# Attention stage, GpSimd gather stream: a small scratch buffer and filler work between the indirect row gathers

A Trainium2 kernel in raw Bass, reviewed for correctness before it was run.

## The reference

~~~python
import numpy as np
import jax
import jax.numpy as jnp
def _softmax(x, axis=-1):
    return jax.nn.softmax(x, axis=axis)
def _gelu(x):
    return jax.nn.gelu(x, approximate=True)
def _silu(x):
    return jax.nn.silu(x)
def _sigmoid(x):
    return jax.nn.sigmoid(x)
def _layernorm(x, axis=-1, eps=1e-05):
    m = jnp.mean(x, axis=axis, keepdims=True)
    v = jnp.var(x, axis=axis, keepdims=True)
    return (x - m) / jnp.sqrt(v + eps)
def _scatter_add(tgt, idx, src, axis=0):
    return tgt.at[idx].add(src)
def _segment_sum(src, seg, n):
    return jax.ops.segment_sum(src, seg, n)
kernel_name = 'mk_audio_tower_d1_tok_audfeat256_r4_81ca60'
def setup_inputs(seed: int=0):
    np.random.seed(seed)
    _w = jnp.asarray
    def _rec_inputs():
        import jax
        import jax.numpy as jnp
        _rk = jax.random.key(seed)
        x = 7.22013e-05 + 1.00017 * jax.random.normal(jax.random.fold_in(_rk, 1), (16, 750, 64), jnp.float32)
        return x
    x = _rec_inputs()
    def _L0_tok_setup():
        import jax, jax.numpy as jnp
        import numpy as np
        B, T, D = (8, 1024, 64)
        N_RECUR = 2
        TW = 15
        STRIDE = 2
        key = jax.random.key(seed)
        ks = jax.random.split(key, 8)
        glorot = (2.0 / (D + D)) ** 0.5
        X = jax.random.normal(ks[0], (B, T, D), dtype=jnp.float32)
        W_in = jax.random.normal(ks[1], (N_RECUR, D, D), dtype=jnp.float32) * glorot
        b_in = jax.random.normal(ks[2], (N_RECUR, D), dtype=jnp.float32) * 0.05
        W_out = jax.random.normal(ks[3], (N_RECUR, D, D), dtype=jnp.float32) * glorot
        b_out = jax.random.normal(ks[4], (N_RECUR, D), dtype=jnp.float32) * 0.05
        core_diag = jnp.ones((D,), dtype=jnp.float32)
        conv_filter = jax.random.normal(ks[5], (TW,), dtype=jnp.float32) * (2.0 / (TW + 1)) ** 0.5
        return {'X': X, 'W_in': W_in, 'b_in': b_in, 'W_out': W_out, 'b_out': b_out, 'core_diag': core_diag, 'conv_filter': conv_filter, 'stride': STRIDE}
    _L0_tok_all = _L0_tok_setup()
    _L0_tok_in = {k: v for k, v in _L0_tok_all.items() if k in ('W_in', 'b_in', 'W_out', 'b_out', 'core_diag', 'conv_filter')}
    del _L0_tok_all
    def _L0_attn_setup():
        import jax, jax.numpy as jnp
        import numpy as np
        B, S, D = (32, 512, 64)
        LN_EPS = 1e-05
        def layer_norm(x, g, b):
            mu = jnp.mean(x, axis=-1, keepdims=True)
            var = jnp.mean(jnp.square(x - mu), axis=-1, keepdims=True)
            return (x - mu) * jax.lax.rsqrt(var + LN_EPS) * g + b
        def gru_scan(x, w_ih, w_hh, b_ih, b_hh):
            H = w_hh.shape[1]
            xp = jnp.einsum('bsd,hd->bsh', x, w_ih) + b_ih
            xp = jnp.swapaxes(xp, 0, 1)
            h0 = jnp.zeros((x.shape[0], H), x.dtype)
            def step(h, xt):
                gh = h @ w_hh.T + b_hh
                r = jax.nn.sigmoid(xt[:, :H] + gh[:, :H])
                z = jax.nn.sigmoid(xt[:, H:2 * H] + gh[:, H:2 * H])
                n = jnp.tanh(xt[:, 2 * H:] + r * gh[:, 2 * H:])
                h_new = (1.0 - z) * n + z * h
                return (h_new, h_new)
            _, ys = jax.lax.scan(step, h0, xp)
            return jnp.swapaxes(ys, 0, 1)
        key = jax.random.key(seed)
        ks = jax.random.split(key, 16)
        s = 1.0 / np.sqrt(D)
        u = lambda k, shape: jax.random.uniform(k, shape, jnp.float32, -s, s)
        return {'x': jax.random.normal(ks[0], (B, S, D), jnp.float32), 'ln_g': jnp.ones((D,), jnp.float32), 'ln_b': jnp.zeros((D,), jnp.float32), 'fwd_w_ih': u(ks[1], (3 * D, D)), 'fwd_w_hh': u(ks[2], (3 * D, D)), 'fwd_b_ih': u(ks[3], (3 * D,)), 'fwd_b_hh': u(ks[4], (3 * D,)), 'rev_w_ih': u(ks[5], (3 * D, D)), 'rev_w_hh': u(ks[6], (3 * D, D)), 'rev_b_ih': u(ks[7], (3 * D,)), 'rev_b_hh': u(ks[8], (3 * D,)), 'gate_w': u(ks[9], (D, 2 * D)), 'gate_b': u(ks[10], (D,)), 'out_w': u(ks[11], (D, D)), 'out_b': u(ks[12], (D,))}
    _L0_attn_all = _L0_attn_setup()
    _L0_attn_in = {k: v for k, v in _L0_attn_all.items() if k in ('ln_g', 'ln_b', 'fwd_w_ih', 'fwd_w_hh', 'fwd_b_ih', 'fwd_b_hh', 'rev_w_ih', 'rev_w_hh', 'rev_b_ih', 'rev_b_hh', 'gate_w', 'gate_b', 'out_w', 'out_b')}
    del _L0_attn_all
    def _L0_ffn_setup():
        import jax, jax.numpy as jnp
        import numpy as np
        DIM = 64
        HEADS = 8
        NUM_KEYS = 64
        NUM_KV = NUM_KEYS ** 2
        PK_TOPK = 16
        FINAL_TOPK = 16
        DIM_KEY = DIM // 2
        P = 2
        def _pk(x, Wq_pk, pk_keys):
            b, n, _ = x.shape
            q = (x @ Wq_pk).reshape(b, n, P, HEADS, DIM_KEY).transpose(2, 0, 1, 3, 4)
            sim = jnp.einsum('pbnhd,pkhd->pbnhk', q, pk_keys)
            scores, idx = jax.lax.top_k(sim, PK_TOPK)
            idx0 = idx[0]
            idx1 = idx[1] * NUM_KEYS
            index = (idx0[..., :, None] + idx1[..., None, :]).reshape(b, n, HEADS, PK_TOPK * PK_TOPK)
            score = (scores[0][..., :, None] + scores[1][..., None, :]).reshape(b, n, HEADS, PK_TOPK * PK_TOPK)
            final_scores, pk_idx = jax.lax.top_k(score, FINAL_TOPK)
            final_indices = jnp.take_along_axis(index, pk_idx, axis=-1)
            final_scores = jax.nn.softmax(final_scores, axis=-1)
            return (final_scores, final_indices)
        key = jax.random.key(seed)
        ks = jax.random.split(key, 7)
        b, n = (2, 256)
        std = 0.02
        x = jax.random.normal(ks[0], (b, n, DIM), dtype=jnp.float32)
        Wq_pk = jax.random.normal(ks[1], (DIM, P * HEADS * DIM_KEY), dtype=jnp.float32) * std
        pk_keys = jax.random.normal(ks[2], (P, NUM_KEYS, HEADS, DIM_KEY), dtype=jnp.float32) * std
        Wq = jax.random.normal(ks[3], (DIM, HEADS * DIM), dtype=jnp.float32) * std
        keys_table = jax.random.normal(ks[4], (NUM_KV * HEADS, DIM), dtype=jnp.float32) * std
        values_table = jax.random.normal(ks[5], (NUM_KV * HEADS, DIM), dtype=jnp.float32) * std
        Wo = jax.random.normal(ks[6], (DIM * HEADS, DIM), dtype=jnp.float32) * std
        return {'x': x, 'Wq_pk': Wq_pk, 'pk_keys': pk_keys, 'Wq': Wq, 'keys_table': keys_table, 'values_table': values_table, 'Wo': Wo}
    _L0_ffn_all = _L0_ffn_setup()
    _L0_ffn_in = {k: v for k, v in _L0_ffn_all.items() if k in ('Wq_pk', 'pk_keys', 'Wq', 'keys_table', 'values_table', 'Wo')}
    del _L0_ffn_all
    return {'x': x, 'L0_tok_W_in': _L0_tok_in['W_in'], 'L0_tok_b_in': _L0_tok_in['b_in'], 'L0_tok_W_out': _L0_tok_in['W_out'], 'L0_tok_b_out': _L0_tok_in['b_out'], 'L0_tok_core_diag': _L0_tok_in['core_diag'], 'L0_tok_conv_filter': _L0_tok_in['conv_filter'], 'L0_attn_ln_g': _L0_attn_in['ln_g'], 'L0_attn_ln_b': _L0_attn_in['ln_b'], 'L0_attn_fwd_w_ih': _L0_attn_in['fwd_w_ih'], 'L0_attn_fwd_w_hh': _L0_attn_in['fwd_w_hh'], 'L0_attn_fwd_b_ih': _L0_attn_in['fwd_b_ih'], 'L0_attn_fwd_b_hh': _L0_attn_in['fwd_b_hh'], 'L0_attn_rev_w_ih': _L0_attn_in['rev_w_ih'], 'L0_attn_rev_w_hh': _L0_attn_in['rev_w_hh'], 'L0_attn_rev_b_ih': _L0_attn_in['rev_b_ih'], 'L0_attn_rev_b_hh': _L0_attn_in['rev_b_hh'], 'L0_attn_gate_w': _L0_attn_in['gate_w'], 'L0_attn_gate_b': _L0_attn_in['gate_b'], 'L0_attn_out_w': _L0_attn_in['out_w'], 'L0_attn_out_b': _L0_attn_in['out_b'], 'L0_ffn_Wq_pk': _L0_ffn_in['Wq_pk'], 'L0_ffn_pk_keys': _L0_ffn_in['pk_keys'], 'L0_ffn_Wq': _L0_ffn_in['Wq'], 'L0_ffn_keys_table': _L0_ffn_in['keys_table'], 'L0_ffn_values_table': _L0_ffn_in['values_table'], 'L0_ffn_Wo': _L0_ffn_in['Wo']}
def reference(x, L0_tok_W_in, L0_tok_b_in, L0_tok_W_out, L0_tok_b_out, L0_tok_core_diag, L0_tok_conv_filter, L0_attn_ln_g, L0_attn_ln_b, L0_attn_fwd_w_ih, L0_attn_fwd_w_hh, L0_attn_fwd_b_ih, L0_attn_fwd_b_hh, L0_attn_rev_w_ih, L0_attn_rev_w_hh, L0_attn_rev_b_ih, L0_attn_rev_b_hh, L0_attn_gate_w, L0_attn_gate_b, L0_attn_out_w, L0_attn_out_b, L0_ffn_Wq_pk, L0_ffn_pk_keys, L0_ffn_Wq, L0_ffn_keys_table, L0_ffn_values_table, L0_ffn_Wo):
    import jax
    import jax.numpy as jnp
    def _L0_tok_ref(X, W_in, b_in, W_out, b_out, core_diag, conv_filter, stride):
        import jax, jax.numpy as jnp
        import numpy as np
        B, T, D = (8, 1024, 64)
        N_RECUR = 2
        TW = 15
        STRIDE = 2
        out = X
        for i in range(W_in.shape[0]):
            out = jnp.tanh(out @ W_in[i] + b_in[i])
        out = jnp.abs(core_diag)[None, None, :] * out * out
        n = W_out.shape[0]
        for i in range(n):
            out = jnp.tanh(out @ W_out[n - 1 - i] + b_out[n - 1 - i])
        tw = conv_filter.shape[0]
        pad = tw // 2
        out = jnp.pad(out, ((0, 0), (pad, pad), (0, 0)))
        d = out.shape[-1]
        kernel = jnp.broadcast_to(conv_filter[:, None, None], (tw, 1, d))
        out_pool = jax.lax.conv_general_dilated(out, kernel, window_strides=(stride,), padding='VALID', dimension_numbers=('NWC', 'WIO', 'NWC'), feature_group_count=d)
        return out_pool
    def _L0_attn_ref(x, ln_g, ln_b, fwd_w_ih, fwd_w_hh, fwd_b_ih, fwd_b_hh, rev_w_ih, rev_w_hh, rev_b_ih, rev_b_hh, gate_w, gate_b, out_w, out_b):
        import jax, jax.numpy as jnp
        import numpy as np
        B, S, D = (32, 512, 64)
        LN_EPS = 1e-05
        def layer_norm(x, g, b):
            mu = jnp.mean(x, axis=-1, keepdims=True)
            var = jnp.mean(jnp.square(x - mu), axis=-1, keepdims=True)
            return (x - mu) * jax.lax.rsqrt(var + LN_EPS) * g + b
        def gru_scan(x, w_ih, w_hh, b_ih, b_hh):
            H = w_hh.shape[1]
            xp = jnp.einsum('bsd,hd->bsh', x, w_ih) + b_ih
            xp = jnp.swapaxes(xp, 0, 1)
            h0 = jnp.zeros((x.shape[0], H), x.dtype)
            def step(h, xt):
                gh = h @ w_hh.T + b_hh
                r = jax.nn.sigmoid(xt[:, :H] + gh[:, :H])
                z = jax.nn.sigmoid(xt[:, H:2 * H] + gh[:, H:2 * H])
                n = jnp.tanh(xt[:, 2 * H:] + r * gh[:, 2 * H:])
                h_new = (1.0 - z) * n + z * h
                return (h_new, h_new)
            _, ys = jax.lax.scan(step, h0, xp)
            return jnp.swapaxes(ys, 0, 1)
        residual = x
        xn = layer_norm(x, ln_g, ln_b)
        fwd_out = gru_scan(xn, fwd_w_ih, fwd_w_hh, fwd_b_ih, fwd_b_hh)
        rev_out = gru_scan(xn[:, ::-1], rev_w_ih, rev_w_hh, rev_b_ih, rev_b_hh)[:, ::-1]
        g = jax.nn.sigmoid(jnp.concatenate([fwd_out, rev_out], axis=-1) @ gate_w.T + gate_b)
        combined = g * fwd_out + (1.0 - g) * rev_out
        out = combined @ out_w.T + out_b
        return out + residual
    def _L0_ffn_ref(x, Wq_pk, pk_keys, Wq, keys_table, values_table, Wo):
        import jax, jax.numpy as jnp
        import numpy as np
        DIM = 64
        HEADS = 8
        NUM_KEYS = 64
        NUM_KV = NUM_KEYS ** 2
        PK_TOPK = 16
        FINAL_TOPK = 16
        DIM_KEY = DIM // 2
        P = 2
        def _pk(x, Wq_pk, pk_keys):
            b, n, _ = x.shape
            q = (x @ Wq_pk).reshape(b, n, P, HEADS, DIM_KEY).transpose(2, 0, 1, 3, 4)
            sim = jnp.einsum('pbnhd,pkhd->pbnhk', q, pk_keys)
            scores, idx = jax.lax.top_k(sim, PK_TOPK)
            idx0 = idx[0]
            idx1 = idx[1] * NUM_KEYS
            index = (idx0[..., :, None] + idx1[..., None, :]).reshape(b, n, HEADS, PK_TOPK * PK_TOPK)
            score = (scores[0][..., :, None] + scores[1][..., None, :]).reshape(b, n, HEADS, PK_TOPK * PK_TOPK)
            final_scores, pk_idx = jax.lax.top_k(score, FINAL_TOPK)
            final_indices = jnp.take_along_axis(index, pk_idx, axis=-1)
            final_scores = jax.nn.softmax(final_scores, axis=-1)
            return (final_scores, final_indices)
        b, n, d = x.shape
        q = (x @ Wq).reshape(b, n, HEADS, DIM) * DIM ** (-0.5)
        kv_scores, indices = _pk(x, Wq_pk, pk_keys)
        offsets = jnp.arange(HEADS, dtype=indices.dtype) * NUM_KV
        ind = indices + offsets[None, None, :, None]
        k = jnp.einsum('bnhk,bnhkd->bnhd', kv_scores, keys_table[ind])
        v = jnp.einsum('bnhk,bnhkd->bnhd', kv_scores, values_table[ind])
        sim = jnp.einsum('bihd,bjhd->bhij', q, k)
        neg = -jnp.finfo(sim.dtype).max
        causal = jnp.tril(jnp.ones((n, n), dtype=bool))
        sim = jnp.where(causal, sim, neg)
        attn = jax.nn.softmax(sim, axis=-1)
        out = jnp.einsum('bhij,bjhd->bhid', attn, v)
        out = out.transpose(0, 2, 1, 3).reshape(b, n, HEADS * DIM)
        return out @ Wo
    h = _L0_tok_ref(x, L0_tok_W_in, L0_tok_b_in, L0_tok_W_out, L0_tok_b_out, L0_tok_core_diag, L0_tok_conv_filter, 2)
    h = h + _L0_attn_ref(_layernorm(h, axis=-1), L0_attn_ln_g, L0_attn_ln_b, L0_attn_fwd_w_ih, L0_attn_fwd_w_hh, L0_attn_fwd_b_ih, L0_attn_fwd_b_hh, L0_attn_rev_w_ih, L0_attn_rev_w_hh, L0_attn_rev_b_ih, L0_attn_rev_b_hh, L0_attn_gate_w, L0_attn_gate_b, L0_attn_out_w, L0_attn_out_b)
    h = h + _L0_ffn_ref(_layernorm(h, axis=-1), L0_ffn_Wq_pk, L0_ffn_pk_keys, L0_ffn_Wq, L0_ffn_keys_table, L0_ffn_values_table, L0_ffn_Wo)
    return h
_drawn_inputs = setup_inputs
def setup_inputs(seed=0):
    import zlib
    import numpy as np
    out = dict(_drawn_inputs(seed))
    spreads = {'L0_tok_core_diag': (1.0, 0.2), 'L0_attn_ln_g': (1.0, 0.6), 'L0_attn_ln_b': (0.0, 0.558)}
    factors = {'L0_attn_fwd_w_hh': 2.907,
     'L0_attn_fwd_b_ih': 5.897,
     'L0_attn_fwd_b_hh': 8.0,
     'L0_attn_rev_w_hh': 3.361,
     'L0_attn_rev_b_ih': 4.79,
     'L0_attn_rev_b_hh': 8.0,
     'L0_attn_gate_b': 8.0,
     'L0_ffn_Wq_pk': 8.0,
     'L0_ffn_pk_keys': 8.0,
     'L0_ffn_Wq': 64.0,
     'L0_ffn_keys_table': 64.0,
     'L0_ffn_values_table': 8.0,
     'L0_ffn_Wo': 8.0}
    for name, (base, spread) in spreads.items():
        noise = np.random.default_rng([zlib.crc32(name.encode()), seed]).standard_normal(out[name].shape)
        drawn = base * np.exp(spread * noise) if base else spread * noise
        out[name] = jnp.asarray(drawn.astype(out[name].dtype))
    for name, factor in factors.items():
        out[name] = (out[name] * factor).astype(out[name].dtype)
    return out
~~~

## The kernel before

This version passed the check below.

Parts that the change does not touch are left out, as marked.

~~~python
from contextlib import ExitStack
import numpy as np
import concourse.bass as bass
from concourse import mybir
ALU = mybir.AluOpType
ACT = mybir.ActivationFunctionType
AX_X = mybir.AxisListType.X
F32 = mybir.dt.float32
U32 = mybir.dt.uint32
U16 = mybir.dt.uint16
B, T_IN, D = 16, 750, 64
TAPS, STRIDE = 15, 2
T = (T_IN - 1) // STRIDE + 1
PAD = TAPS // 2
PAIRS = B // 2
H, K, NK = 8, 16, 64
TT = 125
NT = T // TT
BLK = T_IN // TT
EPS = 1e-5
LOWEST = -3.0e38
HIGHEST = 3.0e38
HK = H * K
SEGMENTS = []
# ... lines 25 to 30 left out
CAND = sum(na * nb for _, na, nb in SEGMENTS)
GROUP = 16
RING = 3
GH = 4
DH = H - GH
CH = 2
ALLD = DH + CH
LASTC = NT - 1
GATHER_HEADS = [GH] * LASTC + [GH - CH]
TOKENS = [HK // (n * K) for n in GATHER_HEADS]
APART = [(TT - 1) // n for n in TOKENS]
PAIR_ROWS = APART[0] + 1
UNITS = [(c, range(t, min(t + GROUP, APART[c] + 1))) for c in range(NT) for t in range(0, APART[c] + 1, GROUP)]
NU = len(UNITS)
PLACES = [u % RING for u in range(NU - 1)] + [1]
REUSED = [next(d for d in range(1, NU) if PLACES[(u - d) % NU] == PLACES[u]) for u in range(NU)]
EATEN = [sum(c <= last for c, _ in UNITS) for last in range(NT)]
GATHERS = sum(len(ts) for _, ts in UNITS)
ROWS_BEFORE = [sum(len(ts) for k, ts in UNITS if k < c) for c in range(NT)]
CHUNKS = NK * NK // 128
HALF = CHUNKS // 2
CORNER = DH * HALF
STEPS = CORNER + HALF // 2
PIECE = 8
SLOTS = 4
PIECES = 4 * DH + HALF // 2
PIECE_USED = [4 * (i + 1) if i < 4 * DH else CORNER + (i - 4 * DH + 1) for i in range(PIECES)]
PARTS = 2 * DH + 2
FIRST_PACED = 54
HEADS = NT * H
LEN = 15
CODE = 2 * K
ROWCODE = GH * NK * NK
FIELDS = [
# ... lines 65 to 67 left out
EARLY = [
# ... lines 69 to 72 left out
HALVES = [("pick", CHUNKS * 128), ("moves", 16 * 128), ("drop", 2 * 128), ("ident", 128), ("place", 2 * ALLD * K)]
WIDTH = sum(w for _, w in FIELDS)
EARLY_WIDTH = sum(w for _, w in EARLY)
HALVES_WIDTH = sum(w for _, w in HALVES)
V_BTOK, V_CORE, V_LNG, V_LNB, V_FILT = 0, 4, 5, 6, 7
V_GATEB = V_FILT + TAPS
V_OUTB = V_GATEB + 1
V_EPS = V_OUTB + 1
V_SIGN = V_EPS + 1
# ... lines 82 to 87 left out
def build(nc, x, pack, early, halves, table, dense, corner, keycodes, minus, out):
    hu = nc.dram_tensor("rows_in", (2, B, D, T), F32).ap()
    with ExitStack() as ctx:
        cst = ctx.enter_context(nc.sbuf_tensor("cst", [128, WIDTH], F32))
        keymat = ctx.enter_context(nc.sbuf_tensor("keymat", [D + ALLD, 1024], F32))
        ps = ctx.enter_context(nc.psum_tensor("ps", [128, 8, 512], F32))
        col = fields(cst, FIELDS)
        with ExitStack() as until_mix:
            hist = until_mix.enter_context(nc.sbuf_tensor("hist", [128, T, B], F32))
            resall = until_mix.enter_context(nc.sbuf_tensor("resall", [128, PAIRS, T], F32))
            with ExitStack() as until_gru:
                def sb(name, shape):
                    return until_gru.enter_context(nc.sbuf_tensor(name, shape, F32))
# ... lines 101 to 110 left out
def token_mixer(nc, x, packs, csts, col, core, steps, resall, ps):
    vec = col["vecs"]
    with ExitStack() as ctx:
        def sb(name, shape):
            return [ctx.enter_context(nc.sbuf_tensor(f"{name}{u}", shape, F32)) for u in range(2)]
        def sem(name):
            return [ctx.enter_context(nc.semaphore(f"a_{name}{u}")) for u in range(2)]
# ... lines 118 to 129 left out
        s_cst, s_setup = (ctx.enter_context(nc.semaphore(n)) for n in ("a_consts_loaded", "a_setup_done"))
# ... lines 131 to 293 left out
def gru(nc, col, steps, states, ps):
    N = 2 * B
    FIRST = 8
    FILL, BUSY_FILL, IDLE_FILL = 8, 7, 11
    chunks = T // LEN
    assert chunks * LEN == T and chunks % 2 == 1
    with ExitStack() as ctx:
        def sb(name, shape, dt=F32):
            return ctx.enter_context(nc.sbuf_tensor(name, shape, dt))
        def sem(name):
            return ctx.enter_context(nc.semaphore(name))
# ... lines 305 to 323 left out
        BIAS_LINKS = 11
# ... lines 325 to 388 left out
        def _(dve):
# ... lines 390 to 432 left out
            run(dve, step)
        @block.gpsimd
        def _(pool):
            nc.gpsimd.nop().then_inc(s_kept, 2)
            def step(s, q, j, more):
                k = (q * LEN + j) % 2
                pool.wait_ge(s_st, s + 2)
                pool.sem_inc(s_passed, 1)
                nc.gpsimd.tensor_copy(states[:, bass.ds(s, 1), :].rearrange("p o b -> p (o b)"), after[:, k, 1::2]).then_inc(s_kept, 1)
            run(pool, step)
def turn_and_fold(nc, col, states, hist, keymat, ps):
    with nc.semaphore("b_key_product") as s_mm, nc.semaphore("b_copied") as s_cp, nc.Block() as block:
# ... lines 445 to 460 left out
def mix(nc, col, hist, resall, hu, ps):
    vec = col["vecs"]
    with ExitStack() as ctx:
        def sb(name, shape):
            return ctx.enter_context(nc.sbuf_tensor(name, shape, F32))
        def sem(name):
            return ctx.enter_context(nc.semaphore(name))
# ... lines 468 to 566 left out
QUARTER = 4
def by_groups(name, count, each):
    return [(f"{name}_{at}", each * QUARTER) for at in range(0, count, QUARTER)]
SLICES = [
# ... lines 571 to 579 left out
LATE = [
# ... lines 581 to 587 left out
ITEMS = [(h, c) for h in (7, 0, 1, 2, 3, 4, 5, 6) for c in range(NT)]
OLD = 5 * NT
STEP = 3.32
SIM_AT = [2 + m * 8 // 3 for m in range(len(ITEMS))]
TURN_AT = [at + 4 for at in SIM_AT]
QUERY_IN = {4: (6, 36), 6: (10, 52), 0: (26, STEPS - 3), 2: (44, STEPS - 3)}
VALUE_IN = {h: (SIM_AT[3 * k] - 2, SIM_AT[3 * k] + 3) for k, h in enumerate((7, 0, 1, 2, 3, 4, 5, 6))}
EAT_IN = [(at, at + 3) for at in (0, 5, 10, 14, 20, 27, 34, 41, 49, 56)]
FLIP_AFTER = 3
AHEAD = 4
SCORE_AT = 3
LATE_TURN_AT = 9
PART_IN = {1: (3, 9), 2: (17, 24), 3: (33, 40), 4: (42, 54), 0: (56, 62)}
# ... lines 601 to 614 left out
            open_ = [(tensor[at], at, which) for at in range(begin, end + 1) for which in whiches if at not in bank[which]]
            end += 1
        _, at, which = min(open_)
        bank[which][at] = key
        tensor[at] += cost
        return at
    score = [max(slot(0, SCORE_AT, ("score", 0), 0.87), slot(1, SCORE_AT, ("score2", 0), 0.87))]
    dve["turned", LASTC] = slot(1, LATE_TURN_AT, ("late", LASTC), 0.25) + 1
    for m, (h, c) in enumerate(ITEMS):
        at = slot(0, SIM_AT[m], ("sim", m), 0.28 + 0.2 * c)
        vector[at + 1] += 0.26 + 0.1 * c
        vector[at + 3] += 0.15
        at = slot(1, TURN_AT[m], ("turn_probs", m), 0.12 * (c + 1))
        tensor[at + 1] += 0.22 * (c + 1)
    for h in (1, 2, 3, 4, 0):
        begin, end = PART_IN[h]
        for half in range(2):
            free = [at for at in range(begin, end + 5) if at not in bank[half] and at + 1 not in bank[half]]
            at = min((at for at in free if at <= max(end, free[0])), key=lambda at: tensor[at] + 0.05 * at)
            bank[half][at] = bank[half][at + 1] = ("part", 2 * h + half)
            begin = at + 1
            tensor[at] += 0.65
            vector[at + 2] += 0.55
            vector[at + 4] += 0.55
    room = [0.0]
    for p in range(STEPS):
        room.append(room[-1] + max(STEP - vector[p], 0.0))
    spent = 0.0
    def spend(step, cost):
        for p in range(step + 1, STEPS + 1):
            room[p] = max(room[step], room[p] - cost)
    def put(key, cost, earliest):
        nonlocal spent
        spent = max(spent, room[earliest])
        dve[key] = max(p for p in range(STEPS) if room[p] <= spent + 0.5 * cost)
        spent += cost
    for name, cost in LATE:
        put((name, LASTC), cost, 0)
        here = dve[name, LASTC]
        if name == "found_b":
            slot(1, here + 1, ("rank_b", LASTC), 0.25)
        if name == "found_c":
            slot(1, here + 1, ("rank_c", LASTC), 0.15)
        if name == "index":
            assert here < LATE_TURN_AT
    spend(dve["turned", LASTC], 2.4)
    for c in range(NT):
        for name, cost in slices(c):
            earliest = {"max_0": score[c] + 2, "weights": act.get(("exp", c), 0) + 1,
                        "ready": act.get(("log", c), 0) + 1, "sums": act.get(("log", c), 0) + 1}.get(name, 0)
            put((name, c), cost, earliest)
            here = dve[name, c]
            if name == "nwhere_12" and c + 1 < NT:
                score.append(max(slot(0, here + 1, ("score", c + 1), 0.87), slot(1, here + 1, ("score2", c + 1), 0.87)))
            if name == "exponents":
                act["exp", c] = here + 1
            if name == "weights":
                act["log", c] = here + 1
            if name == "found":
                slot(1, here + 1, ("rank", c), 0.3)
            if name == "ready":
                at = slot(1, here + 1, ("turn", c), 0.36)
                dve["turned", c] = at + 1
                spend(dve["turned", c], 1.8)
            if name == "sums":
                slot(1, here + 1, ("turn", c), 0.2)
    for h in (7, 0, 1, 2, 3, 4, 5, 6):
        lightest((0,), VALUE_IN[h], ("value", h), 0.73)
    for u in range(NU):
        begin, end = EAT_IN[u]
        open_ = [(tensor[at] + (1.0 if at + 1 in bank[which] else 0.0), at, which) for at in range(begin, end + 2) for which in range(2) if at not in bank[which]]
        _, at, which = min(open_)
        bank[which][at] = ("eat", u)
        tensor[at] += 0.066 * len(UNITS[u][1])
        lightest((0, 1), (at + FLIP_AFTER, at + FLIP_AFTER + 1), ("flip", u), 0.13)
    for h in (4, 6, 0, 2):
        lightest((0,), QUERY_IN[h], ("query", h), 0.73)
    units = [{key: at for at, key in sorted(bank[which].items(), reverse=True)} for which in range(2)]
    return dve, act, units
def present(key, kind):
    name, i = key
    front = name in ("score", "score2", "rank", "turn") or name == "part" and i < 2
    if kind == "prologue":
        return front
    if name in ("rank_b", "rank_c", "late"):
        return kind != "epilogue"
    if kind == "epilogue":
        return name in ("sim", "turn_probs") and i < OLD or name == "value" and i in (7, 0, 1, 2, 3)
    if front:
        return kind != "last"
    if kind == "first":
        return not (name in ("sim", "turn_probs") and i < OLD or name == "value" and i in (7, 0, 1, 2, 3))
    return True
def ordinals(units):
    tables = []
    for first in units:
        table = {}
        for kind in ("prologue", "first", "mid", "last", "epilogue"):
            keys = [key for key, at in sorted(first.items(), key=lambda x: x[1]) if present(key, kind)]
            table[kind] = {key: i + 1 for i, key in enumerate(keys)}
        tables.append(table)
    return tables
def attention(nc, cst, keymat, halves, table, dense, corner, keycodes, minus, hu, out, ps):
    ident = cst["ident"]
    dve_at, act_at, units = places()
    order = ordinals(units)
    size = [{kind: len(table[kind]) for kind in table} for table in order]
    assert max(dve_at.values()) < STEPS and max(max(first.values()) for first in units) < STEPS - 1
    assert all(units[1]["turn", c] >= max(at for first in units for (name, u), at in first.items() if name == "eat" and UNITS[u][0] == c)
               for c in range(LASTC))
    query_order = {h: i for i, h in enumerate(sorted(range(0, H, 2), key=lambda h: units[0]["query", h]))}
    value_order = {h: i for i, h in enumerate(sorted(range(H), key=lambda h: units[0]["value", h]))}
    with ExitStack() as ctx:
        BF16 = mybir.dt.bfloat16
        def sb(name, shape, dt=F32):
            return ctx.enter_context(nc.sbuf_tensor(name, shape, dt))
        def sem(name):
            return ctx.enter_context(nc.semaphore(name))
        rows = sb("rows", [128, RING * GROUP, 2 * D])
        wmat = sb("wmat", [128, 1 + GATHERS, 32])
        summed = sb("summed", [128, 2, 2 * D])
        idxT = sb("idxT", [128, NT, PAIR_ROWS], U32)
        kvT = sb("kvT", [128, H, T])
        kvg = sb("kvg", [128, GH, T])
        vout = sb("vout", [TT, H, NT, D])
        kdup = sb("kdup", [D + ALLD, ALLD, 2, NK])
        kpart = sb("kpart", [D + ALLD, ALLD, 2, 4, NK // 2])
        parts = sb("parts", [128, 2, 2, T], BF16)
        parts_corner = sb("parts_corner", [128, 2, CH * TT], BF16)
        left = sb("left", [128, 2, T])
        dtab = sb("dtab", [128, SLOTS, PIECE * 128])
        half = sb("half", [128, HALVES_WIDTH], BF16)
        ex = sb("ex", [128, 2, 2, 2 * CH * TT])
        w = sb("w", [128, 2, 2, 2 * CH * TT])
        u_front, u_dense = sb("u_front", [D + ALLD, T]), sb("u_dense", [D + ALLD, T])
        h_now = sb("h_now", [128, T])
        rank_front, rank_dense = sb("rank_front", [128, DH * T], BF16), sb("rank_dense", [128, DH * T + CH * TT], BF16)
        sc = sb("sc", [TT, 16, NK])
        top = sb("top", [TT, 16, K])
        topi = sb("topi", [TT, 16, K], U32)
        topf = sb("topf", [TT, 2, GH, K])
        codes = sb("codes", [TT, 2, ALLD, K], U16)
        keycode = sb("keycode", [TT, NK, K], U16)
        cs = sb("cs", [TT, H, CAND])
        ci = sb("ci", [TT, GH, CAND], U32)
        fin = sb("fin", [TT, H, K])
        posi = sb("posi", [TT, GH, K], U32)
        posx = sb("posx", [TT, GH, K], U32)
        away = sb("away", [TT, 2, K, CAND], U32)
        idxf = sb("idxf", [TT, GH, K])
        idxd = sb("idxd", [TT, HK])
        ew = sb("ew", [TT, H, K])
        ewd = sb("ewd", [TT, HK])
        esum = sb("esum", [TT, H])
        einv = sb("einv", [TT, GH])
        lnz = sb("lnz", [TT, ALLD])
        mz = sb("mz", [TT, D + ALLD])
        sel = sb("sel", [TT, ALLD, CAND])
        more = sb("more", [TT, ALLD, 4])
        miss = sb("miss", [TT, 2, NK, K], U16)
        miss4 = away[:].rearrange("p h k c -> p (h k c)").bitcast(U16)[:, 0:ALLD * 2 * NK * 4].rearrange("p (h s k a) -> p h s k a", h=ALLD, s=2, k=NK)
        found = sb("found", [TT, ALLD, 2, NK], BF16)
        qt = sb("qt", [128, H, T])
        sm = sb("sm", [TT, 2, T])
        prob = sb("prob", [TT, 2, T])
        probT = sb("probT", [TT, 2, T])
        mx = sb("mx", [TT, 3, len(ITEMS)])
        osb = sb("osb", [TT, NT, D])
        flat_wmat = wmat[:].rearrange("p t e -> p (t e)")
        hv = fields(half, HALVES)
        pick = hv["pick"].rearrange("p (c k) -> p c k", c=CHUNKS)
        moves = hv["moves"].rearrange("p (r b k) -> p r b k", r=8, b=2)
        drop = hv["drop"].rearrange("p (b k) -> p b k", b=2)
        s_pt, s_hi, s_mid, s_lo = (sem(n) for n in ("d_part_product", "d_part_high", "d_part_middle", "d_part_low"))
        s_kdup, s_blank = sem("d_keys_placed"), sem("c_unused_rows_zeroed")
        s_half, s_code, s_passed = sem("c_halves_loaded"), sem("c_key_codes_loaded"), sem("c_passed")
        s_row, s_h = sem("c_rows_loaded"), sem("c_residual_loaded")
        s_piece = [sem(f"c_piece_loaded{i}") for i in range(SLOTS)]
        s_ucur, s_cur = sem("c_row_promoted"), sem("c_ranks_promoted")
        s_li, s_lt = sem("c_last_indices"), sem("c_last_indices_turned")
        s_X, s_D, s_ex, s_w, s_main, s_acc = (sem(n) for n in ("d_exponent", "d_rank_sum", "d_exp", "d_weight", "d_product", "d_head_copied"))
        s_empty = [sem("c_bank5_emptied"), sem("c_bank6_emptied")]
        s_fs, s_fs2, s_fk = sem("c_score_product"), sem("c_score_product2"), sem("c_scores_used")
        s_fd = sem("c_front_vector_chain")
        s_few, s_fexp, s_es, s_ln = sem("c_exponents_ready"), sem("c_exponentials"), sem("c_sums_ready"), sem("c_sums_logged")
        s_eq, s_eq2, s_rk, s_rk2 = (sem(n) for n in ("c_places_found", "c_late_places_found", "c_rank_product", "c_late_rank_product"))
        s_fi, s_ft, s_um, s_fT = sem("c_indices_and_weights"), sem("c_turned"), sem("c_max_rows_copied"), sem("c_turned_copied")
        s_g = [sem(f"c_gathered{g}") for g in range(RING)]
        s_rf, s_kg = sem("c_row_slots_used"), sem("c_kv_promoted")
        s_fl = sem("c_sums_turned")
        s_av, s_aq = sem("c_vout_product"), sem("c_q_product")
        s_s, s_e, s_ri, s_pn, s_tp = (sem(n) for n in ("c_sim", "c_exp", "c_sum_inverted", "c_probs_scaled", "c_probs_turned"))
        s_o, s_osb, s_out = sem("c_out_summed"), sem("c_out_copied"), sem("c_out_stored")
        block = ctx.enter_context(nc.Block())
        def run(eng, front, promote, begin, step):
            for p in range(STEPS):
                front(p, "prologue", 0, 0)
            begin(0, "prologue")
            def batch(n, kind):
                for p in range(STEPS):
                    step(p, kind, n)
                    if p == 0:
                        promote(n, "prologue" if kind == "first" else "mid")
                    if kind != "last":
                        front(p, kind, n + 1, n * NT + NT)
            batch(0, "first")
            with eng.Fori(0, B - 2) as i:
                batch(i + 1, "mid")
            batch(B - 1, "last")
            for p in range(TURN_AT[OLD] + 1):
                step(p, "epilogue", B)
        def nothing(*_):
            pass
        def is_first(f, upto):
            return isinstance(f, int) and f < upto
        def emptied(which, kind, n, key, before=0):
            sz = size[which]
            after_first = sz["prologue"] + sz["first"]
            rank = order[which][kind][key] - before
            if kind == "prologue":
                return rank
            if kind == "first":
                return sz["prologue"] + rank
            if kind == "epilogue":
                return after_first + (B - 2) * sz["mid"] + sz["last"] + rank
            return n * sz["mid"] + (after_first - sz["mid"] + rank)
        def items(at, p, kind):
            return [m for m in range(len(ITEMS)) if at[m] == p and present(("sim", m), kind)]
        def count(n, m):
            return n * len(ITEMS) + (m - OLD)
        def here(which, p, kind):
            return [key for key, at in units[which].items() if at == p and present(key, kind)]
        def settle(eng):
            eng.sem_inc(s_passed, 1)
        def piece_of(parts, i):
            return parts[:, i // 2 % 2, i % 2, :] if i < 2 * DH else parts_corner[:, i % 2, :]
        @block.sync
        def _(sp):
            def row(b):
                sp.dma_start(u_front[0:64, :], hu[1, bass.ds(b, 1)].rearrange("o d t -> (o d) t")).then_inc(s_row, 16)
            def piece(i):
                h, part = i // 4, slice((i % 4) * PIECE * 128, (i % 4 + 1) * PIECE * 128)
                src = dense[h, :, part] if i < 4 * DH else corner[i - 4 * DH]
                sp.dma_start(dtab[:, i % SLOTS, :], src).then_inc(s_piece[i % SLOTS], 16)
            def store(n):
                sp.wait_ge(s_osb, n)
                dst = out[bass.ds(n - 1, 1)].rearrange("o (c t) d -> t (o c) d", c=NT)
                sp.dma_start(dst, osb[:]).then_inc(s_out, 16)
            def batch(n, kind):
                if kind != "last":
                    sp.wait_ge(s_ucur, n + 1)
                    sp.wait_ge(s_X, n * STEPS + 1)
                    row(n + 1)
                sp.wait_ge(s_cur, n + 1)
                sp.dma_start(h_now[0:64], hu[0, bass.ds(n, 1)].rearrange("o d t -> (o d) t")).then_inc(s_h, 16)
                for i in range(PIECES):
                    if i == 11 and kind != "first":
                        store(n)
                    if not (kind == "last" and i + SLOTS >= PIECES):
                        sp.wait_ge(s_main, n * STEPS + PIECE_USED[i])
                        piece((i + SLOTS) % PIECES)
            sp.dma_start(kdup[D:D + ALLD], minus.rearrange("r h (j k) -> r h j k", j=2)).then_inc(s_kdup, 16)
            row(0)
            for i in range(SLOTS):
                piece(i)
            batch(0, "first")
            with sp.Fori(0, B - 2) as i:
                batch(i + 1, "mid")
            batch(B - 1, "last")
            store(B)
            sp.wait_ge(s_out, 16 * (B + 1))
        @block.gpsimd
        def _(pool):
            for blank in (u_front[D:D + ALLD], keymat[D:D + ALLD], kpart[D:D + ALLD], h_now[64:128], qt[64:128]):
                nc.gpsimd.memset(blank, 0.0).then_inc(s_blank, 1)
            pool.dma_start(half[:], halves[:]).then_inc(s_half, 16)
            pool.dma_start(keycode[:].rearrange("p k a -> p (k a)"), keycodes[:]).then_inc(s_code, 16)
            pool.wait_ge(s_blank, 5)
            nc.gpsimd.memset(wmat[:], 0.0).then_inc(s_blank, 1)
            def gathers(n, paced):
                i = 0
                for u, (c, ts) in enumerate(UNITS):
                    if ts[0] == 0:
                        pool.wait_ge(s_fT, n * NT + (c + 1))
                    pool.wait_ge(s_rf, n * NU + (u + 1 + RING - REUSED[u]))
                    settle(pool)
                    for j, t in enumerate(ts):
                        at, event = divmod(i * (3 * STEPS) // GATHERS, 3)
                        if paced and event == 0:
                            pool.wait_ge(s_w, n * STEPS + (FIRST_PACED - STEPS + at))
                            settle(pool)
                        if paced and event == 1:
                            pool.wait_ge(s_D, n * STEPS + (FIRST_PACED - STEPS + at + 1))
                            settle(pool)
                        if paced and event == 2:
                            pool.wait_ge(s_X, n * STEPS + (FIRST_PACED - STEPS + at + 2))
                            settle(pool)
                        nc.gpsimd.indirect_dma_start(
                            out=rows[:, PLACES[u] * GROUP + j, :], out_offset=None, in_=table[:, :],
                            in_offset=bass.IndirectOffsetOnAxis(ap=idxT[:, c, t:t + 1], axis=0),
                        ).then_inc(s_g[PLACES[u]], 16)
                        i += 1
            gathers(0, False)
            with pool.Fori(0, B - 1) as i:
                gathers(i + 1, True)
        @block.tensor
        def _(pe):
            def mm(out_, lhsT, rhs, start=True, stop=True, open_bank=False):
                return nc.tensor.matmul(out_, lhsT, rhs, start=start, stop=stop, skip_group_check=open_bank)
            nc.tensor.nop().then_inc(s_rf, RING)
            pe.wait_ge(s_half, 16)
            pe.wait_ge(s_kdup, 16 + 4)
            pe.wait_ge(s_blank, 6)
            def free(which, kind, n, key):
                if not (kind == "prologue" and order[which][kind][key] == 1):
                    pe.wait_ge(s_empty[which], emptied(which, kind, n, key, before=1))
            def front(p, kind, b, f0):
                n = b - 1
                for which in range(2):
                    for key in here(which, p, kind):
                        name, c = key
                        f = f0 + c
                        if name == "score":
                            free(0, kind, n, key)
                            pe.wait_ge(s_row, b * 16 + 16)
                            mm(ps[0:TT, 5, :], u_front[:, c * TT:(c + 1) * TT], keymat[:, 0:512]).then_inc(s_fs, 1)
                        if name == "score2":
                            free(1, kind, n, key)
                            pe.wait_ge(s_row, b * 16 + 16)
                            mm(ps[0:TT, 6, :], u_front[:, c * TT:(c + 1) * TT], keymat[:, 512:1024]).then_inc(s_fs2, 1)
                        if name == "part" and c < 2:
                            part(c, kind, n)
                        if name == "rank":
                            free(1, kind, n, key)
                            pe.wait_ge(s_eq, f + 1)
                            for h in range(DH if c < LASTC else 1):
                                last = mm(ps[:, 6, h * TT:(h + 1) * TT], found[:, CH + h].rearrange("p s k -> p (s k)"), hv["ident"][0:TT, 0:TT])
                            last.then_inc(s_rk, 1)
                        if name == "turn":
                            free(1, kind, n, key)
                            pe.wait_ge(s_fi, f + 1)
                            maxima = nc.tensor.transpose(ps[0:D + ALLD, 6, 0:TT], mz[:], ident[0:TT, 0:TT])
                            if c == LASTC:
                                maxima.then_inc(s_ft, 1)
                                continue
                            nc.tensor.transpose(ps[:, 6, 128:128 + TT], idxd[:], ident[0:TT, 0:TT])
                            nc.tensor.transpose(ps[:, 6, 256:256 + TT], ewd[:], ident[0:TT, 0:TT]).then_inc(s_ft, 1)
            def exponent(n, p):
                h, half, r = p // HALF, p % HALF // 8, p % 8
                if r == 0:
                    pe.wait_ge(s_lo, n * PARTS + (2 * h + half + 1 if p < CORNER else PARTS))
                if p == AHEAD:
                    pe.wait_ge(s_cur, n + 1)
                if not (isinstance(n, int) and n == 0 and p == 0):
                    pe.wait_ge(s_ex, n * STEPS + p)
                u = u_front if p < AHEAD else u_dense
                for j in range(2):
                    if p >= CORNER:
                        for i in range(CH):
                            if r == 0:
                                both = ps[:, j, 0:2 * CH * TT].rearrange("p (f h t) -> p f h t", f=2, h=CH)[:, :, i, :]
                                mm(both, kdup[:, i].rearrange("p j k -> p (j k)"),
                                   u[:, LASTC * TT:T].unsqueeze(1).broadcast_to([D + ALLD, 2, TT]), start=(i == 0), stop=True, open_bank=True)
                        last = mm(ps[:, j, 0:2 * CH * TT], moves[:, r, j, :], parts_corner[:].rearrange("p f t -> p (f t)"),
                                  start=False, stop=True, open_bank=True)
                        continue
                    if r == 0 and half == 1:
                        mm(ps[:, j, 0:T], drop[:, j, :], parts[:, h % 2, 0, :], start=False, stop=True, open_bank=True)
                    if r == 0 and half == 0:
                        mm(ps[:, j, 0:T], kdup[:, CH + h].rearrange("p j k -> p (j k)"), u[:, :], start=True, stop=True, open_bank=True)
                    last = mm(ps[:, j, 0:T], moves[:, r, j, :], parts[:, h % 2, half, :], start=False, stop=True, open_bank=True)
                last.then_inc(s_X, 1)
            def part(i, kind, n):
                h, half = i // 2, i % 2
                free(half, kind, n, ("part", i))
                if h == 0:
                    pe.wait_ge(s_row, n * 16 + 32)
                    pe.wait_ge(s_um, n * LASTC + 2 * LASTC)
                else:
                    pe.wait_ge(s_cur, n + 1)
                u = u_front if h == 0 else u_dense
                if h < DH:
                    last = mm(ps[:, 5 + half, 0:T], kpart[:, CH + h, half].rearrange("p a k -> p (a k)"), u[:, :])
                else:
                    for k in range(CH):
                        last = mm(ps[:, 5 + half, k * TT:(k + 1) * TT], kpart[:, k, half].rearrange("p a k -> p (a k)"), u[:, LASTC * TT:T])
                last.then_inc(s_pt, 1)
            def ranks(n, p, kind):
                if p == HALF:
                    pe.wait_ge(s_empty[1], emptied(1, kind, n, ("rank_b", LASTC)))
                if p == CORNER:
                    pe.wait_ge(s_empty[1], emptied(1, kind, n, ("rank_c", LASTC)))
                if not (isinstance(n, int) and n == 0 and p == 0):
                    pe.wait_ge(s_w, n * STEPS + p)
                rank = rank_front if p < AHEAD else rank_dense
                for j in range(2):
                    if p < CORNER:
                        last = mm(ps[:, 2 + j, 0:T], pick[:, (p % HALF) * 2 + j, :], rank[:, p // HALF * T:(p // HALF + 1) * T])
                    else:
                        for half in range(2):
                            last = mm(ps[:, 2 + j, half * CH * TT:(half + 1) * CH * TT], pick[:, half * HALF + (p - CORNER) * 2 + j, :], rank[:, DH * T:])
                last.then_inc(s_D, 1)
            def product(n, p):
                piece = p // 4 if p < CORNER else 4 * DH + p - CORNER
                if p % 4 == 0 or p >= CORNER:
                    pe.wait_ge(s_piece[piece % SLOTS], n * (16 * PIECES // SLOTS) + 16 * (piece // SLOTS + 1))
                pe.wait_ge(s_w, n * STEPS + (p + 1))
                if p % HALF == 0:
                    pe.wait_ge(s_acc, n * (DH + 1) + (p // HALF + 1))
                if p >= CORNER:
                    for at in range(8):
                        j, half, i = at // 4, at // 2 % 2, at % 2
                        col = (half * CH + i) * TT
                        last = mm(ps[:, 4, i * TT:(i + 1) * TT], dtab[:, piece % SLOTS, at * 128:(at + 1) * 128], w[:, p % 2, j, col:col + TT],
                                  start=(p == CORNER and at == 0), stop=(p == STEPS - 1 and at == 7), open_bank=True)
                    last.then_inc(s_main, 1)
                    return
                for j in range(2):
                    at = (p % 4) * 2 + j
                    last = mm(ps[:, 4, 0:T], dtab[:, (p // 4) % SLOTS, at * 128:(at + 1) * 128], w[:, p % 2, j, 0:T],
                              start=(p % HALF == 0 and j == 0), stop=(p % HALF == HALF - 1 and j == 1))
                last.then_inc(s_main, 1)
            def gathered(u, kind, n):
                c, ts = UNITS[u]
                which = 0 if ("eat", u) in units[0] else 1
                free(which, kind, n, ("eat", u))
                if ts[0] == 0:
                    pe.wait_ge(s_fT, n * NT + (c + 1))
                place = PLACES[u]
                landed = [16 * sum(len(UNITS[v][1]) for v in range(upto + 1) if PLACES[v] == place) for upto in (u, NU - 1)]
                pe.wait_ge(s_g[place], n * landed[1] + landed[0])
                size_ = len(ts)
# ... lines 1047 to 1164 left out
        def _(act):
# ... lines 1166 to 1276 left out
            def softmax(m, kind, n):
                J = (ITEMS[m][1] + 1) * TT
# ... lines 1279 to 1283 left out
            def normalise(m, n):
                J = (ITEMS[m][1] + 1) * TT
                act.wait_ge(s_ri, count(n, m) + 1)
                nc.scalar.activation(prob[:, m % 2, 0:J], prob[:, m % 2, 0:J], ACT.Copy, scale=mx[:, 2, m:m + 1]).then_inc(s_pn, 1)
            def turn_probs(m, n):
                J = (ITEMS[m][1] + 1) * TT
# ... lines 1290 to 1333 left out
        def _(dve):
# ... lines 1335 to 1347 left out
            LINKS = [38, 38, 44]
# ... lines 1349 to 1591 left out
            def mask(m, kind, n):
                c = ITEMS[m][1]
                J = (c + 1) * TT
# ... lines 1595 to 1619 left out
def kernel(**inputs):
# ... lines 1621 to 1632 left out
    args = [nc.dram_tensor(name, a.shape, mybir.dt.from_np(a.dtype), kind="ExternalInput").ap()
            for name, a in arrays.items()]
    result = nc.dram_tensor("out_dram", (B, T, D), F32, kind="ExternalOutput").ap()
# ... lines 1636 to 1638 left out
def pack_constants(inputs):
# ... lines 1640 to 1681 left out
    f["lastbias"] = low(np.tile(w["tok_b_out"][0], 6)[None])
# ... lines 1683 to 1726 left out
    g = {"drop": drop.reshape(128, 2 * 128), "pick": pick.reshape(128, CHUNKS * 128), "moves": moves.reshape(128, 16 * 128),
         "ident": np.eye(128, dtype=np.float32),
         "place": np.broadcast_to(np.concatenate([np.tile(np.arange(K), ALLD), np.full(ALLD * K, K)]).astype(np.float32), (128, 2 * ALLD * K))}
# ... lines 1730 to 1739 left out
~~~

## The change

The change spaces out the indirect gathers that GpSimd issues for the key/value rows. After each gather the engine clears a small scratch tensor, `spare`, that no other code reads, so descriptor generation is spread over the batch instead of arriving in bursts. No gather, semaphore count or arithmetic operand changes, so the result should stay the same.

~~~diff
--- before.py
+++ after.py
@@ -741,8 +741,9 @@
         kpart = sb("kpart", [D + ALLD, ALLD, 2, 4, NK // 2])
         parts = sb("parts", [128, 2, 2, T], BF16)
         parts_corner = sb("parts_corner", [128, 2, CH * TT], BF16)
         left = sb("left", [128, 2, T])
+        spare = sb("spare", [1, 512])
         dtab = sb("dtab", [128, SLOTS, PIECE * 128])
         half = sb("half", [128, HALVES_WIDTH], BF16)
         ex = sb("ex", [128, 2, 2, 2 * CH * TT])
         w = sb("w", [128, 2, 2, 2 * CH * TT])
@@ -912,8 +913,9 @@
                         nc.gpsimd.indirect_dma_start(
                             out=rows[:, PLACES[u] * GROUP + j, :], out_offset=None, in_=table[:, :],
                             in_offset=bass.IndirectOffsetOnAxis(ap=idxT[:, c, t:t + 1], axis=0),
                         ).then_inc(s_g[PLACES[u]], 16)
+                        nc.gpsimd.memset(spare[:], 0.0)
                         i += 1
             gathers(0, False)
             with pool.Fori(0, B - 1) as i:
                 gathers(i + 1, True)
~~~

## The check

The check is the build for the chip, then a run in the instruction-level simulator with its race detector on. The run must end, and the outputs must be finite and agree with the reference within bounds. The ways it can end:

A. it passes
B. a data race: two accesses to the same memory (SBUF, PSUM or DRAM) that nothing orders, a PSUM bank conflict among them
C. a semaphore race: a wait that different increments can meet, or an increment or clear that is not ordered with a wait and can change what the wait sees
D. deadlock or hang: instructions wait on each other for ever, whether the build finds the cycle, the simulator stops, or the run times out
E. NaN or inf turns up in an output or on the way
F. wrong values: finite, but they differ from the reference by more than the check allows
G. a read of memory that was never written or still holds another tile's data, or an access out of bounds
H. the build refuses the kernel: no space, an operand or instruction that the hardware rules do not allow, or a check of the builder such as low-precision accumulation
I. the chip stops the program with an error

## The review, before the run

**Scope.** The change adds one allocation, `spare = sb("spare", [1, 512])`. It also adds one instruction per gather, `nc.gpsimd.memset(spare[:], 0.0)`, with no `then_inc` and no wait. With `APART` = [62, 62, 31], the units hold 63 + 63 + 32 = 158 gathers. The memset therefore runs 158 times in `gathers(0, False)` and 158 times in each of the 15 trips of `Fori(0, B - 1)`.

**The scratch buffer against itself (least trusted).** Every memset writes the same 2 KiB on partition 0. In the unpaced first batch, the waits on `s_fT` and `s_rf` stand only at the head of a unit. Inside unit 0 the stream is gather, memset, gather, memset, sixteen times over.

Nothing in that stream waits for an earlier memset to finish, and the memset increments no semaphore. The paced trips wait on `s_w`, `s_D` and `s_X`, which the visible code ties to the dense pipeline. None of them follows from a memset's completion. The only order between two writes of `spare` is GpSimd's program order.

Whether that suffices depends on the detector. The Trainium skill's GPSIMD Engine Reference says completion gates only whoever waits on the instruction's semaphore and does not hold back the next Pool instruction. One partition belongs to one Q7 core, so silicon would probably write in order, and the data are equal zeros. A detector that takes order from semaphores still sees write after write.

The surrounding code suggests such a detector:
- The DVE carries a same-engine chain semaphore, `c_front_vector_chain`, with `LINKS = [38, 38, 44]`.
- The Pool stream has `pool.wait_ge(s_blank, 5)` before `memset(wmat[:], 0.0)`, although `wmat` overlaps none of the five blanks. That wait makes sense if Pool completions are not taken as ordered by program order.
- The unfenced PE accumulations are no counterexample, because matmuls on PE complete in program order.

**SBUF space.** `spare` costs 2048 bytes on every partition, although it uses one.
- The visible attention tensors plus `keymat` come to about 198 000 bytes. The largest are `rows` 24 576, `wmat` 20 352, `dtab` 16 384, `half` 13 440, and `kvT` and `qt` 12 000 each, taking `CAND` as about 50.
- Against roughly 212 992 usable bytes, about 15 000 remain for `cst` and padding.
- The width of `cst` is not shown. The new tensor fits if `cst` stays below about 3 200 columns.
- The overlay of `miss4` on `away` shows that space was already managed. A refusal is possible but not the most likely outcome.

**Semaphore counts.** The memset increments nothing, so `s_blank` still ends at 6 for `pe.wait_ge(s_blank, 6)`. `s_g[PLACES[u]]` still gets 16 per gather, matching `landed`. `s_rf` and `s_passed` are unchanged. Safe.

**Progress.** Pool only gets later. All its waits are `wait_ge` on counts that grow, and no new wait edge exists. A 512-element memset is short beside the planned `STEPS` × 3.32 µs = 72 × 3.32, about 239 µs, per batch. No deadlock.

**Gather data.** `rows`, `idxT` and `wmat` are disjoint from `spare`. Reuse of a `rows` slot is still guarded by `s_rf`, and its reading by `s_g`. Safe.

**Uninitialised reads and numerics.** `spare` is never read, and the value written is a finite zero. No output depends on it. Safe.

**Operand rules.** An F32 memset on one partition starting at partition 0 of SBUF from GpSimd is legal, and no PSUM is touched. Sharing the SBUF port with VectorE affects timing only.

Chances: A 0.23, B 0.56, C 0.02, D 0.02, E 0.005, F 0.01, G 0.01, H 0.14, I 0.005.

Forecast: B.

## The result

The version failed with a data race.

~~~text
RaceCondition: Single-core race (core 0)
WRITE(spare) without proper synchronization with prior op WRITE(spare) which is Pool instruction #389, but this WRITE is only synchronized with Pool instructions through #387.
Prior Instruction I-3259 :  PL Memset out=[dt.float32@spare_set:[[512, 1], [1, 512]]] mode=Const constant=0 
Current Instruction I-3263 :  PL Memset out=[dt.float32@spare_set:[[512, 1], [1, 512]]] mode=Const constant=0 
~~~

## The repair

A later version passed the same check. Against the failing version:

~~~diff
--- before.py
+++ after.py
@@ -786,18 +786,19 @@
         pick = hv["pick"].rearrange("p (c k) -> p c k", c=CHUNKS)
         moves = hv["moves"].rearrange("p (r b k) -> p r b k", r=8, b=2)
         drop = hv["drop"].rearrange("p (b k) -> p b k", b=2)
         s_pt, s_hi, s_mid, s_lo = (sem(n) for n in ("d_part_product", "d_part_high", "d_part_middle", "d_part_low"))
         s_kdup, s_blank = sem("d_keys_placed"), sem("c_unused_rows_zeroed")
         s_half, s_code, s_passed = sem("c_halves_loaded"), sem("c_key_codes_loaded"), sem("c_passed")
         s_row, s_h = sem("c_rows_loaded"), sem("c_residual_loaded")
         s_piece = [sem(f"c_piece_loaded{i}") for i in range(SLOTS)]
         s_ucur, s_cur = sem("c_row_promoted"), sem("c_ranks_promoted")
+        s_spare = sem("c_spare_filled")
         s_li, s_lt = sem("c_last_indices"), sem("c_last_indices_turned")
         s_X, s_D, s_ex, s_w, s_main, s_acc = (sem(n) for n in ("d_exponent", "d_rank_sum", "d_exp", "d_weight", "d_product", "d_head_copied"))
         s_empty = [sem("c_bank5_emptied"), sem("c_bank6_emptied")]
         s_fs, s_fs2, s_fk = sem("c_score_product"), sem("c_score_product2"), sem("c_scores_used")
         s_fd = sem("c_front_vector_chain")
         s_few, s_fexp, s_es, s_ln = sem("c_exponents_ready"), sem("c_exponentials"), sem("c_sums_ready"), sem("c_sums_logged")
         s_eq, s_eq2, s_rk, s_rk2 = (sem(n) for n in ("c_places_found", "c_late_places_found", "c_rank_product", "c_late_rank_product"))
         s_fi, s_ft, s_um, s_fT = sem("c_indices_and_weights"), sem("c_turned"), sem("c_max_rows_copied"), sem("c_turned_copied")
         s_g = [sem(f"c_gathered{g}") for g in range(RING)]
@@ -908,19 +909,21 @@
                             pool.wait_ge(s_D, n * STEPS + (FIRST_PACED - STEPS + at + 1))
                             settle(pool)
                         if paced and event == 2:
                             pool.wait_ge(s_X, n * STEPS + (FIRST_PACED - STEPS + at + 2))
                             settle(pool)
                         nc.gpsimd.indirect_dma_start(
                             out=rows[:, PLACES[u] * GROUP + j, :], out_offset=None, in_=table[:, :],
                             in_offset=bass.IndirectOffsetOnAxis(ap=idxT[:, c, t:t + 1], axis=0),
                         ).then_inc(s_g[PLACES[u]], 16)
-                        nc.gpsimd.memset(spare[:], 0.0)
+                        if not (isinstance(n, int) and n == 0 and i == 0):
+                            pool.wait_ge(s_spare, n * GATHERS + i)
+                        nc.gpsimd.memset(spare[:], 0.0).then_inc(s_spare, 1)
                         i += 1
             gathers(0, False)
             with pool.Fori(0, B - 1) as i:
                 gathers(i + 1, True)
         @block.tensor
         def _(pe):
             def mm(out_, lhsT, rhs, start=True, stop=True, open_bank=False):
                 return nc.tensor.matmul(out_, lhsT, rhs, start=start, stop=stop, skip_group_check=open_bank)
             nc.tensor.nop().then_inc(s_rf, RING)
~~~

## Which parts matter

Each of these was run through the same check:

- only the part of the repair at lines 795 to 795 (from `s_li, s_lt = sem("c_last_indices"), sem("c_last_indices_turned")`) of the failing version: failed with a data race, as before

## Why

**The fault.** The failing version adds `nc.gpsimd.memset(spare[:], 0.0)` after every indirect gather. All of these memsets write the whole of one tensor, `spare`, which has a single copy. The memset carries no `then_inc`, so no semaphore records that it has completed, and no later instruction can wait for it directly.

**The order of events.** Inside a unit, in code order, the Pool stream is gather j, memset, gather j+1, memset. In `gathers(0, False)` the waits on `s_fT` and `s_rf` stand before the loop over `ts`. Nothing between two memsets of one unit is a wait. In the paced batches `pool.wait_ge(s_w, ...)`, `s_D` or `s_X` may stand between two memsets, but none of those semaphores is incremented by a memset. Only Pool program order separates the two writes.

The message says exactly this. The earlier memset, I-3259, is Pool instruction #389. The later one, I-3263, is synchronized with Pool instructions only through #387. Both entries name `spare` with the same pattern, so this is a write after a write by the same engine. The checker does not accept program order on Pool as an order between them.

**What removes it.** The repair changes the memset to `nc.gpsimd.memset(spare[:], 0.0).then_inc(s_spare, 1)` and puts `pool.wait_ge(s_spare, n * GATHERS + i)` before it.

`GATHERS` is 63 + 63 + 32 = 158. Number the memsets from zero over the whole run as k = n·158 + i. Memset k waits for k, and exactly k memsets stand before it, each adding 1. The wait therefore holds only when all earlier memsets have completed.

The ends fit too. Memset 0 is exempted by the `isinstance` test and has no predecessor. The first memset of the first trip of the `Fori` has n = 1 and i = 0, and waits for 158, the number of increments that `gathers(0, False)` makes. The last has n = 15 and i = 157, and waits for 15·158 + 157 = 2527 of 2528 increments in all.

Only memsets increment `s_spare`, so no other increment can meet the wait. Every increment waited for comes from an instruction earlier in the same stream, so the wait cannot hang.

**Which lines count.** The line `s_spare = sem("c_spare_filled")` was run alone and failed with a data race as before. Declaring the semaphore orders nothing; it is needed only because the other lines name it. The cure is the wait and the increment together. An increment alone or a wait alone was not run. By the code, an increment without a wait would leave the pair unordered, and a wait without the increment could never be met after memset 0.

This is a real order by completion, not a way round the check. The first message named only `spare`, and the repaired version passed the whole check, so the added buffer also fits in SBUF and the check found no second fault behind the first.

**What stays open.** The message does not say which batch or unit I-3259 belongs to, nor which instruction supplied the synchronization through #387. Dropping the memset and `spare`, which would restore the version that passed, needs no semaphore either.

## On a chip

Harm on a chip is unlikely. Every write stores the same 0.0 and nothing in the printed code reads `spare`, and by the Trainium skill's GPSIMD Engine Reference partition 0 belongs to one Q7 core, which starts the next instruction after finishing its share of the last. This rests on the code and that page; no chip run is shown.

## The review in hindsight

The review was right in letter and in place. The deciding step was: "Nothing in that stream waits for an earlier memset to finish, and the memset increments no semaphore." It also checked that the paced waits on `s_w`, `s_D` and `s_X` do not follow from a memset's completion, which closes the escape that the pacing might have supplied an order.

One supporting argument was indirect. The review read `pool.wait_ge(s_blank, 5)` before `memset(wmat[:], 0.0)` as a sign that the checker ignores Pool program order. Since `wmat` overlaps none of the five blanks, that wait orders no pair of accesses to the same bytes. It orders the sixth memset after the first five, but does not show how a pair of writes to the same bytes is judged. The chain semaphore `c_front_vector_chain` on VectorE was a further hint, though it concerns another engine and its uses are in lines left out. The SBUF doubt, put at 0.14 for H, was reasonable with the width of `cst` left out; the run closed it.

## What to carry to other kernels

When filler or delay instructions are added to a stream, treat their scratch output as a buffer like any other. If successive GpSimd instructions write the same bytes, this check wants each ordered by completion on the one before, even though they run on the same engine and even if nobody reads the result. Look for the `then_inc` first: an instruction without one cannot be waited for directly. When a chain semaphore is added, check that the k-th instruction, counted from zero, waits for exactly k increments, across the boundary from the unrolled batch into the loop.
